# A change to a kernel

A Trainium2 kernel in raw Bass. Each change is traced through the code before it is run; then its result is given, and at the end why.

## The inputs

The reference program's inputs, by name, type and shape:

~~~text
L0_attn_a_x: float32 [4, 1024, 256]
L0_attn_a_kernel: float32 [3, 16, 256, 64]
L0_attn_a_WO: float32 [1, 1024, 256]
L0_attn_b_w_down_q: float32 [128, 256]
L0_attn_b_w_down_kv: float32 [128, 256]
L0_attn_b_w_up_q: float32 [1024, 128]
L0_attn_b_w_up_k: float32 [1024, 128]
L0_attn_b_w_up_v: float32 [1024, 128]
L0_attn_b_w_out: float32 [256, 1024]
L0_attn_b_ln_scale: float32 [256]
L0_attn_b_ln_bias: float32 [256]
L0_ffn_w1: float32 [256, 1024]
L0_ffn_b1: float32 [1024]
L0_ffn_w2: float32 [1024, 256]
L0_ffn_b2: float32 [256]
~~~

## The kernel

This version passes the check below. Parts that the changes do not touch are left out, as marked.

~~~python
from contextlib import ExitStack
import numpy as np
import concourse.bass as bass
from concourse import mybir
F32 = mybir.dt.float32
F32R = mybir.dt.float32r
ACT = mybir.ActivationFunctionType
ALU = mybir.AluOpType
AX_X = mybir.AxisListType.X
P = 128
B, S, E = 4, 1024, 256
H, D = 16, 64
FF = 1024
TILES = B * S // P
BLOCK = 512
BLOCKS = B * S // BLOCK
BT = BLOCK // P
# ... lines 18 to 20 left out
HALVES = S // BLOCK
EPS = 1e-5
PAIRS = H // 2
NPAIR = B * PAIRS
NGROUP = NPAIR * HALVES
BODIES = NPAIR // 2
assert B % 2 == 0 and PAIRS % 2 == 0 and KT == 8 and HALVES == 2
def due(t, per_body, c):
    value = t * per_body + c
    return max(value, 0) if isinstance(value, int) else value
def live(t, per_body, c, total):
    return not isinstance(t, int) or 0 <= per_body * t + c < total
# ... lines 33 to 38 left out
class BlockNorm:
    def __init__(self, nc, ctx, name, consts):
        sb = lambda n, shape: ctx.enter_context(nc.sbuf_tensor(f"{name}_{n}", shape, F32))
        sem = lambda n: ctx.enter_context(nc.semaphore(f"{name}_{n}"))
        self.consts = consts
        self.parts = sb("parts", [P, BT, 2, 3])
        self.both, self.diff, self.sq = sb("both", [P, BT, 3]), sb("diff", [P, BT]), sb("sq", [P, BT])
# ... lines 46 to 49 left out
    def stats(self, dve, t, c, src):
        for j in range(BT):
            dve.bn_stats(self.parts[:, j, :, :].rearrange("p a b -> p (a b)"), src(j)).then_inc(self.s_stats, 1)
        even, odd = self.parts[:, :, 0, :], self.parts[:, :, 1, :]
        dve.wait_ge(self.s_stats, due(t, 2 * BT, BT * (c + 1)))
        dve.tensor_tensor(self.diff[:], even[:, :, 1], odd[:, :, 1], ALU.subtract).then_inc(self.s_var, 1)
        dve.tensor_tensor(self.both[:], even, odd, ALU.add).then_inc(self.s_var, 1)
        dve.wait_ge(self.s_var, due(t, 8, 4 * c + 1))
        dve.scalar_tensor_tensor(self.sq[:], self.diff[:], 0.25, self.diff[:],
                                 ALU.mult, ALU.mult).then_inc(self.s_var, 1)
        dve.wait_ge(self.s_var, due(t, 8, 4 * c + 3))
        dve.scalar_tensor_tensor(self.var[:], self.both[:, :, 2], 1.0 / E, self.sq[:],
                                 ALU.mult, ALU.add).then_inc(self.s_var, 1)
    def power(self, pool, t, c):
        zero, eps, minus_half = self.consts
        pool.wait_ge(self.s_var, due(t, 8, 4 * (c + 1)))
        pool.tensor_tensor(self.ve[:], self.var[:], eps[:].to_broadcast([P, BT]), ALU.add).then_inc(self.s_rstd, 1)
        pool.wait_ge(self.s_rstd, due(t, 4, 2 * c + 1))
        pool.tensor_tensor(self.rstd[:], self.ve[:], minus_half[:].to_broadcast([P, BT]), ALU.pow).then_inc(self.s_rstd, 1)
    def shifts(self, dve, t, c):
        dve.wait_ge(self.s_rstd, due(t, 4, 2 * c + 2))
        dve.scalar_tensor_tensor(self.shift[:], self.both[:, :, 1], -0.5, self.rstd[:],
                                 ALU.mult, ALU.mult).then_inc(self.s_shift, 1)
# ... lines 73 to 86 left out
def transpose_block(pe, dst, h, ident, done):
    for c in range(EC):
        for j in range(BT):
            mm = pe.transpose(dst[:, c, j * P:(j + 1) * P], h[:, j, c * P:(c + 1) * P], ident[:])
        mm.then_inc(done, 1)
def store_block(eng, scratch, t, c, src, done):
    u = c % 2
    eng.dma_start(scratch[t + c // 2, :, :, u * BLOCK:(u + 1) * BLOCK].bitcast(F32),
                 src.bitcast(F32)).then_inc(done, 16)
def load_ahead(sp, scratch, ahead):
    feat, s_feat = ahead
    sp.dma_start(feat[:].bitcast(F32), scratch[0].bitcast(F32)).then_inc(s_feat, 16)
def features_a(nc, x_in, x, ident, consts, scratch, ahead):
    with ExitStack() as ctx:
        sb = lambda n, shape, dt=F32: ctx.enter_context(nc.sbuf_tensor(f"fa_{n}", shape, dt))
        sem = lambda n: ctx.enter_context(nc.semaphore(f"fa_{n}"))
# ... lines 103 to 106 left out
        s_x, s_out = [sem("s_x0"), sem("s_x1")], [sem("s_out0"), sem("s_out1")]
        s_h, s_t, s_hi, s_lo = sem("s_h"), sem("s_t"), sem("s_hi"), sem("s_lo")
        tiles = x_in.rearrange("(n p) e -> p n e", p=P)
        def dve_window(dve, t, u):
            if live(t, 2, u, BLOCKS):
                dve.wait_ge(s_x[u], due(t, 16, 16))
# ... lines 113 to 121 left out
        def lo(dve, t, c):
            for k in range(EC):
                dve.wait_ge(s_hi, due(t, 2 * EC, EC * c + k + 1))
                dve.tensor_tensor(hT[:, c % 2, 2 * k + 1, :], ps[:, c % 2, k, :],
                                  hT[:, c % 2, 2 * k, :].bitcast(F32), ALU.subtract).then_inc(s_lo, 1)
# ... lines 127 to 134 left out
        def act_window(act, t, u):
            if live(t, 2, u, BLOCKS):
                act.wait_ge(s_out[u], due(t, 16, 0))
                for k in range(EC):
                    act.wait_ge(s_t, due(t, 2 * EC, EC * u + k + 1))
                    act.activation(hT[:, u, 2 * k, :], ps[:, u, k, :], ACT.Copy).then_inc(s_hi, 1)
# ... lines 141 to 143 left out
        def sp_window(sp, t, u):
            if live(t, 2, u, BLOCKS):
                sp.wait_ge(s_x[u], due(t, 16, 0))
                sp.dma_start(x[:, bass.ds(t * 2 * BT + u * BT, BT), :],
                             tiles[:, bass.ds(t * 2 * BT + u * BT, BT), :]).then_inc(s_x[u], 16)
# ... lines 149 to 169 left out
def ffn(nc, name, x, ident, consts, w1, b1, w2, b2, out=None, inner=None):
    with ExitStack() as ctx:
        sb = lambda n, shape, dt=F32: ctx.enter_context(nc.sbuf_tensor(f"{name}_{n}", shape, dt))
        psum = lambda n, shape: ctx.enter_context(nc.psum_tensor(f"{name}_{n}", shape, F32))
        sem = lambda n: ctx.enter_context(nc.semaphore(f"{name}_{n}"))
        LAG, GR = 3, 4
# ... lines 176 to 186 left out
        py = psum("py", [P, BT, BLOCK])
# ... lines 188 to 193 left out
        if inner is not None:
            w_down, ln_affine, scratch, ahead = inner
# ... lines 196 to 208 left out
        def w1_products(pe, t, c):
# ... lines 210 to 213 left out
            cols = slice(f * P, (f + 1) * P)
            prods = [(k, w, part) for k in range(EC) for w, part in split3(w1h, w1l)]
            for i, (k, w, part) in enumerate(prods):
                mm = pe.matmul(pf[:, c % 2, :], w[:, k, cols], hT[:, b % 2, 2 * k + part, :],
                               start=i == 0, stop=i == len(prods) - 1)
            mm.then_inc(s_f, 1)
        def w2_products(pe, t, c):
# ... lines 221 to 224 left out
            for j in range(BT):
# ... lines 226 to 228 left out
                for i, (a, w) in enumerate(((gh, w2h), (gh, w2l), (gl, w2h))):
                    mm = pe.matmul(py[:, j, 0:E], a[:, c % GR, rows], w[:, f, :],
                                   start=f == 0 and i == 0, stop=f == FC - 1 and i == 2)
            mm.then_inc(s_y, 1)
        def pe_window(pe, t, u):
            for s in range(FC):
# ... lines 235 to 239 left out
                if s == 0 and inner is not None and live(t, 2, u - 2, BLOCKS):
# ... lines 241 to 244 left out
                    for which in range(2):
                        prods = [(k, w, part) for k in range(EC) for w, part in split3(wdh, wdl)]
                        for i, (k, w, part) in enumerate(prods):
                            mm = pe.matmul(pt[:, which, :], w[:, k, which, :], h2T[:, 2 * k + part, :],
                                           start=i == 0, stop=i == len(prods) - 1)
                        mm.then_inc(s_c, 1)
# ... lines 251 to 263 left out
        def act_window(act, t, u):
            for s in range(FC):
                c = FC * u + s
                if live(t, 2 * FC, c, CHUNKS):
# ... lines 268 to 274 left out
                    act.activation(gh[:, c % GR, :], g[:, c % GR, :], ACT.Copy).then_inc(s_gh, 1)
                if s == 1 and inner is not None and live(t, 2, u - 2, BLOCKS):
                    act.wait_ge(s_out, due(t, 32, 16 * (u - 2)))
                    for which in range(2):
                        act.wait_ge(s_c, due(t, 4, 2 * (u - 2) + which + 1))
                        act.activation(cT[:, 2 * which, :], pt[:, which, :], ACT.Copy).then_inc(s_chi, 1)
                if s == 2 and live(t, 2, u + 1, BLOCKS):
                    act.wait_ge(s_f, due(t, 2 * FC, FC * u))
                    for k in range(EC):
                        act.wait_ge(s_t, due(t, 2 * EC, EC * (u + 1) + k + 1))
                        act.activation(hT[:, (u + 1) % 2, 2 * k, :], pt[:, k, :], ACT.Copy).then_inc(s_hi, 1)
                if s == 6 and inner is not None and live(t, 2, u - 1, BLOCKS):
                    for k in range(EC):
                        act.wait_ge(s_t2, due(t, 2 * EC, EC * (u - 1) + k + 1))
                        act.wait_ge(s_h2lo, due(t, 2 * EC, EC * (u - 2) + k + 1))
                        act.activation(hf[:, k, :], pt[:, k, :], ACT.Identity, bias=affine[:, EC + k:EC + k + 1],
                                       scale=affine[:, k:k + 1]).then_inc(s_hf, 1)
                    for k in range(EC):
                        act.wait_ge(s_hf, due(t, 2 * EC, EC * (u - 1) + k + 1))
                        act.wait_ge(s_c, due(t, 4, 2 * (u - 1)))
                        act.activation(h2T[:, 2 * k, :], hf[:, k, :], ACT.Copy).then_inc(s_h2hi, 1)
        def dve_window(dve, t, u):
            for s in range(FC):
                c = FC * u + s - 1
                if live(t, 2 * FC, c, CHUNKS):
                    dve.wait_ge(s_gh, due(t, 2 * FC, c + 1))
                    dve.wait_ge(s_y, due(t, 2 * FC, c - GR + 1))
                    dve.tensor_tensor(gl[:, c % GR, :], g[:, c % GR, :], gh[:, c % GR, :].bitcast(F32),
                                      ALU.subtract).then_inc(s_gl, 1)
# ... lines 304 to 310 left out
                if s == 1 and inner is not None and live(t, 2, u - 2, BLOCKS):
                    for which in range(2):
                        dve.wait_ge(s_chi, due(t, 4, 2 * (u - 2) + which + 1))
                        dve.tensor_tensor(cT[:, 2 * which + 1, :], pt[:, which, :],
                                          cT[:, 2 * which, :].bitcast(F32), ALU.subtract).then_inc(s_clo, 1)
                if s == 3 and live(t, 2, u + 1, BLOCKS):
                    for k in range(EC):
                        dve.wait_ge(s_hi, due(t, 2 * EC, EC * (u + 1) + k + 1))
                        dve.tensor_tensor(hT[:, (u + 1) % 2, 2 * k + 1, :], pt[:, k, :],
                                          hT[:, (u + 1) % 2, 2 * k, :].bitcast(F32), ALU.subtract).then_inc(s_lo, 1)
                if s == LAG and live(t, 2, u - 1, BLOCKS):
# ... lines 322 to 325 left out
                    for j in range(BT):
                        dve.tensor_tensor(xnew[:, j, :], x_tile(t, u - 1, j), py[:, j, 0:E],
                                          ALU.add).then_inc(s_xa, 1)
# ... lines 329 to 344 left out
                if s == 7:
                    for k in range(EC):
                        dve.wait_ge(s_h2hi, due(t, 2 * EC, EC * (u - 1) + k + 1))
                        dve.tensor_tensor(h2T[:, 2 * k + 1, :], hf[:, k, :], h2T[:, 2 * k, :].bitcast(F32),
                                          ALU.subtract).then_inc(s_h2lo, 1)
        def pool_window(pool, t, u):
            if live(t, 2, u + 1, BLOCKS):
# ... lines 352 to 354 left out
                pool.tensor_tensor(xs, xs, b2s[:].unsqueeze(1).to_broadcast([P, BT, E]), ALU.add).then_inc(s_b, 1)
            if live(t, 2, u - 1, BLOCKS):
                dst = x[:, bass.ds(t * 2 * BT + (u - 1) * BT, BT), :]
                if inner is not None:
# ... lines 359 to 361 left out
                    pool.tensor_tensor(dst, xnew[:], xn[:], ALU.add).then_inc(s_res, 1)
# ... lines 363 to 375 left out
        def _(sp):
# ... lines 377 to 384 left out
            if out is not None:
                sp.wait_ge(s_res, 16 * BLOCKS)
            if inner is not None:
                sp.wait_ge(s_out, 2 * 16)
                load_ahead(sp, scratch, ahead)
# ... lines 390 to 395 left out
        def _(pool):
            pool.wait_ge(s_bias, 32)
            pool_window(pool, -1, 1)
            if inner is not None:
# ... lines 400 to 403 left out
                pool.tensor_tensor(flat(wdl), wdr[:], flat(wdh).bitcast(F32), ALU.subtract).then_inc(s_wds, 1)
            run_bodies(pool, pool_window, BLOCKS // 2, False)
        @block.scalar
        def _(act):
            act_window(act, -1, 1)
            for s, hi, raw in ((s_w[0], w1h, w1r), (s_w[1], w2h, w2r)):
                act.wait_ge(s, 16)
                for a, b in zip(halves(hi), halves(raw)):
                    act.activation(a, b, ACT.Copy).then_inc(s_whi, 1)
            act.wait_ge(s_bias, 32)
            if inner is not None:
                act.wait_ge(s_wd, 32)
            run_bodies(act, act_window, BLOCKS // 2, False)
            if inner is not None:
                act_window(act, BLOCKS // 2, 1)
        @block.vector
        def _(dve):
            dve_window(dve, -1, 1)
            n = 0
            for hi, lo, raw in ((w1h, w1l, w1r), (w2h, w2l, w2r)):
                for a, b, c in zip(halves(lo), halves(raw), halves(hi)):
                    n += 1
                    dve.wait_ge(s_whi, n)
                    dve.tensor_tensor(a, b, c.bitcast(F32), ALU.subtract).then_inc(s_wlo, 1)
            run_bodies(dve, dve_window, BLOCKS // 2, False)
            if inner is not None:
                dve_window(dve, BLOCKS // 2, 1)
        @block.tensor
        def _(pe):
            pe_window(pe, -1, 1)
            pe.wait_ge(s_wlo, 2)
            run_bodies(pe, pe_window, BLOCKS // 2, False)
            if inner is not None:
                pe_window(pe, BLOCKS // 2, 1)
def attention(nc, name, x, scratch, ahead, w_qk, w_v, w_out, zero, scale, rope):
    with ExitStack() as ctx:
        sb = lambda n, shape, dt=F32: ctx.enter_context(nc.sbuf_tensor(f"{name}_{n}", shape, dt))
        psum = lambda n, shape: ctx.enter_context(nc.psum_tensor(f"{name}_{n}", shape, F32))
        sem = lambda n: ctx.enter_context(nc.semaphore(f"{name}_{n}"))
        WC, VC = w_qk.shape[2] // 2, w_v.shape[2]
        VW = 2 * P
        wk_r, wk_h, wk_l = sb("wk_r", [P, WC]), sb("wk_h", [P, WC], F32R), sb("wk_l", [P, WC], F32R)
        wq_r, wq_h, wq_l = sb("wq_r", [P, WC]), sb("wq_h", [P, WC], F32R), sb("wq_l", [P, WC], F32R)
        wv_r, wv_h, wv_l = sb("wv_r", [P, VC]), sb("wv_h", [P, VC], F32R), sb("wv_l", [P, VC], F32R)
        wo = sb("wo", [P, 2, E])
        nat_h, nat_l = sb("nat_h", [P, 2, BLOCK], F32R), sb("nat_l", [P, 2, BLOCK], F32R)
        k1, k2 = sb("k1", [P, 2, 2, S], F32R), sb("k2", [P, 2, 2, S], F32R)
        q1, q2 = sb("q1", [P, 4, 2, BLOCK], F32R), sb("q2", [P, 4, 2, BLOCK], F32R)
        nmax = sb("nmax", [P, 2, 2, BT], F32R)
        p = sb("p", [P, 4, 2, 2 * BLOCK])
# ... lines 454 to 465 stand in the diff
        ps_o = psum("ps_o", [P, BLOCK])
        feat, s_feat = ahead
        s_init, s_tab = sem("s_init"), sem("s_tab")
        s_wkr, s_wqr, s_wvr, s_wor = sem("s_wkr"), sem("s_wqr"), sem("s_wvr"), sem("s_wor")
        s_wk, s_wq, s_wv = sem("s_wk"), sem("s_wq"), sem("s_wv")
        s_unit, s_nat_h, s_nat_l = sem("s_unit"), sem("s_nat_h"), sem("s_nat_l")
        s_turn = sem("s_turn")
        s_stack = [sem(f"s_stack{i}") for i in range(4)]
        s_vp, s_v, s_vmove = sem("s_vp"), sem("s_v"), sem("s_vmove")
        s_m, s_red, s_shift = sem("s_m"), sem("s_red"), sem("s_shift")
        s_s, s_exp, s_pv, s_sum = sem("s_s"), sem("s_exp"), sem("s_pv"), sem("s_sum")
        s_r, s_rb, s_rq, s_recip = sem("s_r"), sem("s_rb"), sem("s_rq"), sem("s_recip")
        s_row, s_rinv, s_oraw, s_norm = sem("s_row"), sem("s_rinv"), sem("s_oraw"), sem("s_norm")
# ... lines 479 to 487 stand in the diff
            if c % 8 == 0:
                if g % 2 == 0:
                    for half in range(2):
# ... lines 491 to 501 stand in the diff
                pe.wait_ge(s_shift, due(t, 128, 32 * (u + 1)))
            for i in range(4):
                e = 16 * u + 4 * b + i
                kt, head = 2 * b + i // 2, i % 2
                pe.wait_ge(s_exp, due(t, 64, e - (0, 3, 3, 2)[i]))
                keys = slice(kt * P, (kt + 1) * P)
                pe.matmul(ps_s[:, i % 3, :], k1[:, par, head, keys], q1[:, slot, head, :], start=True, stop=False)
                pe.matmul(ps_s[:, i % 3, :], k2[:, par, head, keys], q2[:, slot, head, :],
                          start=False, stop=True).then_inc(s_s, 1)
        def values(pe, t, w, b):
            par = (w // 2) % 2
            pe.wait_ge(s_exp, due(t, 64, 16 * w + 4 * (b + 1)))
            if b == 0:
                pe.wait_ge(s_oraw, due(t, 4, w))
                if par == 1:
                    pe.wait_ge(s_vmove, due(t, 1, w // 4 + 1))
            if par == 0:
                pe.wait_ge(s_v, due(t, 8, 8 * (w // 4) + 2 * (b + 1)))
            for i in range(2):
                kt = 2 * b + i
                for head in (i, 1 - i):
                    rows = slice(D * head, D * (head + 1))
                    mm = pe.matmul(ps_o[rows, :], v[:, par, kt, rows], p[:, b, i, head * BLOCK:(head + 1) * BLOCK],
# ... lines 525 to 560 stand in the diff
            else:
                blocks = [(c, 2 * c) for c in range(EC)]
            cols = slice(half * BLOCK, (half + 1) * BLOCK)
            prods = [(wb, fb, w, f) for wb, fb in blocks for w, f in ((w_h, 0), (w_h, 1), (w_l, 0))]
            for i, (wb, fb, w, f) in enumerate(prods):
                mm = pe.matmul(ps_t[:, 0, :], w[:, wb * P:(wb + 1) * P], feat[:, fb + f, cols],
                               start=i == 0, stop=i == len(prods) - 1)
# ... lines 568 to 584 stand in the diff
            for b in range(4):
# ... lines 586 to 608 stand in the diff
                act.wait_ge(s_unit, due(t, 8, n + 1))
# ... lines 610 to 644 stand in the diff
                    for i in range(4):
# ... lines 646 to 678 stand in the diff
            xs = tile_of(x, (body // (PAIRS // 2)) * KT + 4 * (g % 2) + 2 * half, 2)
            dve.tensor_tensor(xs, xs, ps_t[:, 1, :], ALU.add).then_inc(s_x, 1)
# ... lines 681 to 706 stand in the diff
            pool_round(pool, hi[:], raw[:], zero).then_inc(s_split, 1)
            pool.wait_ge(s_split, due(t, 2 * per_body, 2 * pair + 1))
            pool.tensor_tensor(lo[:], raw[:], hi[:].bitcast(F32), ALU.subtract).then_inc(s_split, 1)
        def pool_window(pool, t, u):
            for b in range(4):
                w, bb = (u, b - 1) if b else (u - 1, 3)
                if live(t, 4, w, NGROUP):
                    pool.wait_ge(s_exp, due(t, 64, 16 * w + 4 * (bb + 1)))
                    out = rs[:, w % 2, :]
                    if bb == 0:
                        pool.wait_ge(s_r, due(t, 8, 2 * (w - 1)))
                        pool.tensor_tensor(out, p[:, 0, 0, :], p[:, 0, 1, :], ALU.add).then_inc(s_sum, 1)
                    else:
# ... lines 720 to 738 stand in the diff
            pair, which, half = n // 4, (n % 4) // 2, n % 2
            for head in range(2):
                rows = slice(D * head, D * (head + 1)) if rope is None else slice(head, P, 2)
                hi, lo = nat_h[rows, half, :].bitcast(F32), nat_l[rows, half, :].bitcast(F32)
                if which == 0:
                    cols = slice(half * BLOCK, (half + 1) * BLOCK)
                    places = ((k1[0:D, pair % 2, head, cols], hi), (k1[D:P, pair % 2, head, cols], lo),
                              (k2[D:P, pair % 2, head, cols], hi))
                else:
                    slot = (2 * pair + half) % 4
                    places = ((q1[0:D, slot, head, :], hi), (q1[D:P, slot, head, :], hi),
# ... lines 750 to 765 stand in the diff
        def shift(sp, g, head):
            sp.dma_start(q2[0:1, g % 4, head, :].rearrange("o (p a) -> o p a", a=BT).bitcast(F32),
                         nmax[:, g % 2, head, :].bitcast(F32)).then_inc(s_shift, 16)
# ... lines 769 to 806 stand in the diff
            if u % 2 == 1 and live(t, 8, n, 4 * NPAIR):
# ... lines 808 to 815 stand in the diff
                stack(sp, n)
                stack(sp, n + 1)
        def run(eng, window):
            for u in range(4):
                window(eng, -1, u)
            for u in range(4):
                window(eng, 0, u)
            with eng.Fori(1, BODIES - 1) as t:
                for u in range(4):
                    window(eng, t, u)
            for u in range(4):
                window(eng, BODIES - 1, u)
            for u in range(3):
                window(eng, BODIES, u)
        block = ctx.enter_context(nc.Block())
# ... lines 831 to 836 stand in the diff
                sp.dma_start(sin_t[:], rope[1]).then_inc(s_tab, 16)
            sp.wait_ge(s_init, 5)
# ... lines 839 to 844 stand in the diff
            pool.wait_ge(s_init, 3)
            pool.memset(k2[0:1, :, :, :].bitcast(F32), 1.0).then_inc(s_init, 2)
            run(pool, pool_window)
        @block.vector
        def _(dve):
            if rope is not None:
                dve.wait_ge(s_tab, 32)
            run(dve, dve_window)
        @block.scalar
        def _(act):
            run(act, act_window)
        @block.tensor
        def _(pe):
            pe.wait_ge(s_init, 5)
            run(pe, pe_window)
def hybrid_stack(nc, x_in, wa_qk, wa_v, wa_out, wb_down, ln_affine, wb_qk, wb_v, wb_out, rope, w1, b1, w2, b2, out):
    feat_a = nc.dram_tensor("feat_a", [B, P, 4, S], F32R).ap()
    feat_b = nc.dram_tensor("feat_b", [B, P, 4, S], F32R).ap()
    with ExitStack() as ctx:
        feat = ctx.enter_context(nc.sbuf_tensor("feat", [P, 4, S], F32R))
        ahead_a, ahead_b = ((feat, ctx.enter_context(nc.semaphore(n))) for n in ("s_feat_a", "s_feat_b"))
        x = ctx.enter_context(nc.sbuf_tensor("x", [P, TILES, E], F32))
        ident = ctx.enter_context(nc.sbuf_tensor("ident", [P, P], F32))
        zero, eps, minus_half = (ctx.enter_context(nc.sbuf_tensor(n, [P, 1], F32))
                                 for n in ("zero", "eps", "minus_half"))
        s_id = ctx.enter_context(nc.semaphore("s_id"))
        with nc.Block() as block:
            @block.gpsimd
            def _(pool):
                pool.memset(ident[:], 0.0).then_inc(s_id, 1)
                pool.wait_ge(s_id, 1)
                pool.affine_select(out=ident[:], in_=ident[:], compare_op=ALU.not_equal, fill=1.0, base=0,
# ... lines 877 to 882 left out
        attention(nc, "a", x, feat_a, ahead_a, wa_qk, wa_v, wa_out, zero, 1.0 / (D * D * H), None)
        ffn(nc, "f1", x, ident, consts, w1, b1, w2, b2, inner=(wb_down, ln_affine, feat_b, ahead_b))
        attention(nc, "b", x, feat_b, ahead_b, wb_qk, wb_v, wb_out, zero, 1.0 / D ** 0.5, rope)
        ffn(nc, "f2", x, ident, consts, w1, b1, w2, b2, out=out)
def rope_order():
    row = np.arange(P)
    odd, dim, head = row // D, (row % D) // 2, row % 2
    return head * D + 2 * dim + odd
def rope_tables():
    inv_freq = 1.0 / 10000.0 ** (np.arange(0, D, 2, dtype=np.float32) / D)
    freqs = np.outer(np.arange(S, dtype=np.float32), inv_freq)
# ... lines 894 to 896 left out
    sign = np.where(row < D, 1.0, -1.0).astype(np.float32)
    pick = (row % D) // 2
    return np.ascontiguousarray(np.stack([cos.T[pick], sin.T[pick] * sign[:, None]]).astype(np.float32))
def kernel(**inputs):
# ... lines 901 to 903 left out
    ka = g["L0_attn_a_kernel"].reshape(3, PAIRS, 2, EC, P, D)
    wa_qk = ka[:2].transpose(1, 4, 0, 3, 2, 5).reshape(PAIRS, P, 2 * EC * P)
    wa_v = ka[2].reshape(PAIRS // 2, 4, EC, P, D).transpose(0, 3, 2, 1, 4).reshape(PAIRS // 2, P, EC * 2 * P)
    wa_out = g["L0_attn_a_WO"][0].reshape(D, PAIRS, 2, E).transpose(1, 2, 0, 3).reshape(PAIRS, P, E)
    up = {n: g["L0_attn_b_w_up_" + n].reshape(PAIRS, P, P) for n in "qkv"}
    wb_qk = np.stack([up["q"], up["k"]], 1)[:, :, rope_order()].transpose(0, 3, 1, 2).reshape(PAIRS, P, 2 * P)
    wb_v = up["v"].reshape(PAIRS // 2, 2 * P, P).transpose(0, 2, 1)
    wb_out = g["L0_attn_b_w_out"].T.reshape(PAIRS, P, E)
    down = np.stack([g["L0_attn_b_w_down_q"], g["L0_attn_b_w_down_kv"]])
    wb_down = down.reshape(2, P, EC, P).transpose(3, 2, 0, 1).reshape(P, EC * 2 * P)
    ln_affine = np.stack([g["L0_attn_b_ln_scale"], g["L0_attn_b_ln_bias"]]).reshape(2 * EC, P).T
    arrays = {
        "x_in": g["L0_attn_a_x"].reshape(B * S, E), "wa_qk": wa_qk, "wa_v": wa_v, "wa_out": wa_out,
# ... lines 917 to 928 left out
~~~

## The check

Each version is built for the chip and then run in the instruction-level simulator with its race detector on. The run must end, and the outputs must be finite and agree with the reference within bounds. A version can fail by a data race, a semaphore race, a deadlock, NaN or inf, wrong values, a read of memory that it has not written, or a refusal by the build. The simulator fills memory that was never written with NaN and refuses most reads of bytes that still belong to an earlier tile.

## Change 1, to the kernel above

~~~diff
--- before.py
+++ after.py
@@ -454,12 +454,12 @@
         rs = sb("rs", [P, 2, 2 * BLOCK])
         ones = sb("ones", [P, D])
         v, v_next = sb("v", [P, 2, KT, P]), sb("v_next", [P, KT, P])
-        o = sb("o", [P, 2, BLOCK])
+        o = sb("o", [P, 4, BLOCK])
         rb, rinv = sb("rb", [P, BLOCK]), sb("rinv", [P, BLOCK])
         rq, rqi = sb("rq", [P, 2, BT]), sb("rqi", [P, 2, BT])
         if rope is not None:
             cos_t, sin_t = sb("cos_t", [P, S]), sb("sin_t", [P, S])
-            turn = sb("turn", [P, BLOCK])
+            turn, rot = sb("turn", [P, BLOCK]), sb("rot", [P, BLOCK])
         ps_s = psum("ps_s", [P, 3, BLOCK])
         ps_x = psum("ps_x", [P, 2, BLOCK])
         ps_t = psum("ps_t", [P, 2, BLOCK])
@@ -479,9 +479,11 @@
         s_o, s_x = sem("s_o"), sem("s_x")
         SD = 16 * 6
         def units(u, b):
-            return 2 * u + 6 + b if b in (0, 1) else None
+            return {1: 2 * u + 7, 3: 2 * u + 8}.get(b)
+        def converted(u, b):
+            return {0: 2 * u + 6, 2: 2 * u + 7}.get(b)
         def v_units(u, b):
-            return 4 + 2 * (u - 2) + (b - 2) if u in (2, 3) and b in (2, 3) else None
+            return {(2, 0): 4, (2, 2): 5, (3, 0): 6, (3, 2): 7}.get((u, b))
         def maxima(pe, t, c):
             g, qi, head = c // 8, (c % 8) // 2, c % 2
             pair, slot = g // 2, g % 4
@@ -491,11 +493,10 @@
                         pe.wait_ge(s_stack[half], due(t, 2 * SD, SD * (pair + 1)))
                 pe.wait_ge(s_stack[2 + g % 2], due(t, 2 * SD, SD * (pair + 1)))
             pe.wait_ge(s_red, due(t, 32, c))
-            cols = slice(qi, BLOCK, BT)
-            pe.matmul(ps_x[:, 0, :], q1[0:D, slot, head, cols], k1[0:D, pair % 2, head, 0:BLOCK],
-                      start=True, stop=True).then_inc(s_m, 1)
-            pe.matmul(ps_x[:, 1, :], q1[D:P, slot, head, cols], k2[D:P, pair % 2, head, BLOCK:S],
-                      start=True, stop=True).then_inc(s_m, 1)
+            for half in range(2):
+                mm = pe.matmul(ps_x[:, half, :], q1[:, slot, head, qi:BLOCK:BT],
+                               k1[:, pair % 2, head, half * BLOCK:(half + 1) * BLOCK], start=True, stop=True)
+            mm.then_inc(s_m, 1)
         def scores(pe, t, u, b):
             par, slot = (u // 2) % 2, u % 4
             if b == 0:
@@ -525,36 +526,40 @@
                                    start=kt == 0, stop=kt == KT - 1)
                     if i == 1:
                         mm.then_inc(s_pv, 1)
-        def row_sums(pe, t, g):
+        def row_sums(pe, t, u):
+            g = u - 1
             pe.wait_ge(s_sum, due(t, 28, 7 * (g + 1)))
-            pe.wait_ge(s_x, due(t, 8, 2 * (g - 1)))
+            pe.wait_ge(s_x, due(t, 8, 2 * (u - 2)))
+            if u in (2, 3):
+                pe.wait_ge(s_v, due(t, 8, 8 + 4 * (u - 1)) if live(t, 1, 1, BODIES) else 0)
             for head in range(2):
                 pe.matmul(ps_t[D * head:D * (head + 1), 1, :], ones[:], rs[:, g % 2, head * BLOCK:(head + 1) * BLOCK],
                           start=True, stop=True).then_inc(s_r, 1)
-        def out_project(pe, t, g, half):
+        def out_project(pe, t, u, g, half):
             par = (g // 2) % 2
             pe.wait_ge(s_norm, due(t, 4, g + 1))
             pe.wait_ge(s_wor, due(t, 32, 16 * (g // 2 + 1)))
-            if half == 0:
-                pe.wait_ge(s_rb, due(t, 4, g + 2 if live(t, 4, g + 1, NGROUP) else g + 1))
             pe.wait_ge(s_x, due(t, 8, 2 * g + half))
+            if half == 0 and live(t, 4, g + 1, NGROUP):
+                pe.wait_ge(s_rb, due(t, 4, g + 2))
+            if half == 1 and u in (2, 3) and live(t, 1, 1, BODIES):
+                pe.wait_ge(s_v, due(t, 8, 8 + 4 * (u - 2) + 2))
             for i in range(2):
                 qi = 2 * half + i
-                mm = pe.matmul(ps_t[:, 1, i * E:(i + 1) * E], o[:, g % 2, qi * P:(qi + 1) * P], wo[:, par, :],
+                mm = pe.matmul(ps_t[:, 1, i * E:(i + 1) * E], o[:, g % 4, qi * P:(qi + 1) * P], wo[:, par, :],
                                start=True, stop=True)
             mm.then_inc(s_o, 1)
         def project_qk(pe, t, u, n):
             pair, which, half = n // 4, (n % 4) // 2, n % 2
-            if which == 0 and half == 0:
+            if n % 4 == 0:
                 pe.wait_ge(s_feat, due(t, 16, 16 * (pair // 2 + 1)))
                 pe.wait_ge(s_wk, due(t, 4, 2 * (pair + 1)))
-            if which == 1 and half == 0:
+            if n % 4 == 2:
                 pe.wait_ge(s_wq, due(t, 4, 2 * (pair + 1)))
-            pe.wait_ge(s_nat_l, due(t, 8, n))
-            if u == 3 and half == 0:
-                pe.wait_ge(s_v, due(t, 8, 8 + 4))
-            if u == 0 and half == 0:
-                pe.wait_ge(s_v, due(t, 8, 8))
+            if rope is None:
+                pe.wait_ge(s_nat_l, due(t, 8, n))
+            else:
+                pe.wait_ge(s_turn, due(t, 32, 4 * n - 1))
             w_h, w_l = (wk_h, wk_l) if which == 0 else (wq_h, wq_l)
             if rope is not None:
                 blocks = [(0, 2 - 2 * which)]
@@ -568,17 +573,16 @@
             mm.then_inc(s_unit, 1)
         def project_v(pe, t, u, n):
             if n % 4 == 0:
+                pe.wait_ge(s_feat, due(t, 16, 32))
                 pe.wait_ge(s_wv, due(t, 2, 2 * 2))
-            if n % 2 == 0:
-                pe.wait_ge(s_nat_l, due(t, 8, 2 * u + 8))
-            else:
-                pe.wait_ge(s_v, due(t, 8, 2 * n))
+            pe.wait_ge(s_x, due(t, 8, 2 * (u - 3) + 1 + n % 2))
+            pe.wait_ge(s_rb, due(t, 4, u - 1))
             blocks = [(0, 2)] if rope is not None else [(c, 2 * c) for c in range(EC)]
             prods = [(wb, fb, w, f) for wb, fb in blocks for w, f in ((wv_h, 0), (wv_h, 1), (wv_l, 0))]
             for i in range(2):
                 kt = 2 * (n % 4) + i
                 for m, (wb, fb, w, f) in enumerate(prods):
-                    mm = pe.matmul(ps_t[:, 0, i * VW:(i + 1) * VW], feat[:, fb + f, kt * P:(kt + 1) * P],
+                    mm = pe.matmul(ps_t[:, 1, i * VW:(i + 1) * VW], feat[:, fb + f, kt * P:(kt + 1) * P],
                                    w[:, wb * VW:(wb + 1) * VW], start=m == 0, stop=m == len(prods) - 1)
             mm.then_inc(s_vp, 1)
         def pe_window(pe, t, u):
@@ -586,23 +590,26 @@
                 c = 8 * (u + 1) + 2 * b + 1
                 if live(t, 32, c, 8 * NGROUP):
                     maxima(pe, t, c)
-                w, bb = (u, b - 1) if b else (u - 1, 3)
-                if live(t, 4, w, NGROUP):
-                    values(pe, t, w, bb)
-                if b == 1 and live(t, 4, u - 1, NGROUP):
-                    row_sums(pe, t, u - 1)
+                if live(t, 4, u, NGROUP):
+                    scores(pe, t, u, b)
                 if live(t, 32, c + 1, 8 * NGROUP):
                     maxima(pe, t, c + 1)
-                if live(t, 4, u, NGROUP):
-                    scores(pe, t, u, b)
+                n = v_units(u, b)
+                if n is not None and live(t, 1, 1, BODIES):
+                    project_v(pe, t, u, n)
                 n = units(u, b)
                 if n is not None and live(t, 8, n, 4 * NPAIR):
                     project_qk(pe, t, u, n)
-                n = v_units(u, b)
-                if n is not None and live(t, 1, 1, BODIES):
-                    project_v(pe, t, u, n)
-                if b >= 2 and live(t, 4, u - 2, NGROUP):
-                    out_project(pe, t, u - 2, b - 2)
+                if b == 1 and live(t, 4, u - 3, NGROUP):
+                    out_project(pe, t, u, u - 3, 1)
+                if b == 3 and live(t, 4, u - 2, NGROUP):
+                    out_project(pe, t, u, u - 2, 0)
+                w = {0: u - 1, 2: u}.get(b)
+                if w is not None and live(t, 4, w, NGROUP):
+                    values(pe, t, w, 2 - b)
+                    values(pe, t, w, 3 - b)
+                if b == 2 and live(t, 4, u - 1, NGROUP):
+                    row_sums(pe, t, u)
         def convert_hi(act, t, n):
             half, which = n % 2, (n % 4) // 2
             if rope is None:
@@ -610,35 +617,36 @@
             else:
                 act.wait_ge(s_turn, due(t, 32, 4 * (n + 1)))
             act.wait_ge(s_stack[(n + 2) % 4], due(t, 2 * SD, SD * ((n - 2) // 4 + 1)))
-            act.activation(nat_h[:, half, :], ps_t[:, 0, :], ACT.Copy,
+            act.activation(nat_h[:, half, :], ps_t[:, 0, :] if rope is None else rot[:], ACT.Copy,
                            scale=scale if which == 1 else 1.0).then_inc(s_nat_h, 1)
         def keep_v(act, t, n):
             act.wait_ge(s_vp, due(t, 4, n + 1))
             act.wait_ge(s_vmove, due(t, 1, n // 4))
             act.wait_ge(s_pv, due(t, 32, 32 * (n // 4) - 16))
             j = n % 4
-            src = ps_t[:, 0, :].rearrange("p (a b) -> p a b", b=VW)
+            src = ps_t[:, 1, :].rearrange("p (a b) -> p a b", b=VW)
             act.activation(v[:, 0, 2 * j:2 * j + 2, :], src[:, :, 0:P], ACT.Copy).then_inc(s_v, 1)
             act.activation(v_next[:, 2 * j:2 * j + 2, :], src[:, :, P:VW], ACT.Copy).then_inc(s_v, 1)
         def act_window(act, t, u):
             for b in range(4):
-                n = units(u, b - 1)
-                converting = n is not None and live(t, 8, n, 4 * NPAIR)
-                if converting and rope is None:
-                    convert_hi(act, t, n)
-                n = {(2, 3): 4, (3, 0): 5, (3, 3): 6}.get((u, b))
-                if n is not None and live(t, 1, 1, BODIES):
-                    keep_v(act, t, n)
-                if (u, b) == (0, 0) and live(t, 1, 0, BODIES):
-                    keep_v(act, t, 3)
+                if b == 1 and live(t, 4, u - 1, NGROUP):
+                    act.wait_ge(s_pv, due(t, 32, 8 * u))
+                    act.wait_ge(s_o, due(t, 8, 2 * (u - 4)))
+                    act.activation(o[:, (u - 1) % 4, :], ps_o[:], ACT.Copy).then_inc(s_oraw, 1)
+                if b == 1 and u in (2, 3) and live(t, 1, 1, BODIES):
+                    keep_v(act, t, 2 * u)
+                if b == 3 and live(t, 4, u - 1, NGROUP):
+                    act.wait_ge(s_r, due(t, 8, 2 * u))
+                    act.wait_ge(s_rinv, due(t, 128, 32 * (u - 1)))
+                    act.activation(rb[:], ps_t[:, 1, :], ACT.Copy).then_inc(s_rb, 1)
                 if (u, b) == (0, 2) and live(t, 1, 0, BODIES):
+                    if live(t, 1, 1, BODIES):
+                        act.wait_ge(s_unit, due(t, 8, 8))
+                        act.dma_start(feat[:].bitcast(F32), scratch[(t + 1) // (PAIRS // 2)].bitcast(F32)
+                                      ).then_inc(s_feat, 16)
                     act.wait_ge(s_v, due(t, 8, 8))
                     act.wait_ge(s_pv, due(t, 32, 0))
                     act.activation(v[:, 1, :, :], v_next[:], ACT.Copy).then_inc(s_vmove, 1)
-                if b == 0 and live(t, 4, u - 1, NGROUP):
-                    act.wait_ge(s_pv, due(t, 32, 8 * u))
-                    act.wait_ge(s_o, due(t, 8, 2 * (u - 2)))
-                    act.activation(o[:, (u - 1) % 2, :], ps_o[:], ACT.Copy).then_inc(s_oraw, 1)
                 if live(t, 4, u, NGROUP):
                     act.wait_ge(s_pv, due(t, 32, 8 * (u - 1) + 2 * (b + 1)))
                     act.wait_ge(s_sum, due(t, 28, 7 * (u - 1) + 2 * b + 1))
@@ -646,33 +654,36 @@
                         act.wait_ge(s_s, due(t, 64, 16 * u + 4 * b + i + 1))
                         act.activation(p[:, b, i // 2, (i % 2) * BLOCK:(i % 2 + 1) * BLOCK], ps_s[:, i % 3, :],
                                        ACT.Exp).then_inc(s_exp, 1)
-                if converting and rope is not None:
-                    convert_hi(act, t, units(u, b - 1))
-                if b == 1 and live(t, 4, u - 1, NGROUP):
-                    act.wait_ge(s_r, due(t, 8, 2 * u))
-                    act.wait_ge(s_rinv, due(t, 128, 32 * (u - 1)))
-                    act.activation(rb[:], ps_t[:, 1, :], ACT.Copy).then_inc(s_rb, 1)
+                if b == 2 and u in (2, 3) and live(t, 1, 1, BODIES):
+                    keep_v(act, t, 2 * u + 1)
+                n = converted(u, b)
+                if n is not None and live(t, 8, n, 4 * NPAIR):
+                    convert_hi(act, t, n)
         def reduce(dve, t, c):
             g, qi, head = c // 8, (c % 8) // 2, c % 2
-            dve.wait_ge(s_m, due(t, 64, 2 * (c + 1)))
+            dve.wait_ge(s_m, due(t, 32, c + 1))
             if c % 8 == 0:
                 dve.wait_ge(s_shift, due(t, 128, 32 * (g - 1)))
             dve.reduce_max(nmax[:, g % 2, head, qi:qi + 1], ps_x[:].rearrange("p a b -> p (a b)"), AX_X,
                            negate=True).then_inc(s_red, 1)
-        def rotate(dve, t, n):
+        def rotate_odd(dve, t, n):
             cols = slice((n % 2) * BLOCK, (n % 2 + 1) * BLOCK)
             dve.wait_ge(s_unit, due(t, 8, n + 1))
+            dve.wait_ge(s_turn, due(t, 32, 4 * n))
             dve.tensor_tensor(turn[0:D, :], ps_t[D:P, 0, :], sin_t[D:P, cols], ALU.mult).then_inc(s_turn, 1)
             dve.tensor_tensor(turn[D:P, :], ps_t[0:D, 0, :], sin_t[0:D, cols], ALU.mult).then_inc(s_turn, 1)
-            dve.wait_ge(s_turn, due(t, 32, 4 * n + 2))
-            dve.tensor_tensor(ps_t[:, 0, :], ps_t[:, 0, :], cos_t[:, cols], ALU.mult).then_inc(s_turn, 1)
+        def rotate_even(dve, t, n):
+            cols = slice((n % 2) * BLOCK, (n % 2 + 1) * BLOCK)
+            dve.wait_ge(s_nat_l, due(t, 8, n))
+            dve.tensor_tensor(rot[:], ps_t[:, 0, :], cos_t[:, cols], ALU.mult).then_inc(s_turn, 1)
             dve.wait_ge(s_turn, due(t, 32, 4 * n + 3))
-            dve.tensor_tensor(ps_t[:, 0, :], ps_t[:, 0, :], turn[:], ALU.add).then_inc(s_turn, 1)
+            dve.tensor_tensor(rot[:], rot[:], turn[:], ALU.add).then_inc(s_turn, 1)
         def convert_lo(dve, t, n):
             half, which = n % 2, (n % 4) // 2
             dve.wait_ge(s_nat_h, due(t, 8, n + 1))
-            dve.scalar_tensor_tensor(nat_l[:, half, :], ps_t[:, 0, :], scale if which == 1 else 1.0,
-                                     nat_h[:, half, :].bitcast(F32), ALU.mult, ALU.subtract).then_inc(s_nat_l, 1)
+            dve.scalar_tensor_tensor(nat_l[:, half, :], ps_t[:, 0, :] if rope is None else rot[:],
+                                     scale if which == 1 else 1.0, nat_h[:, half, :].bitcast(F32),
+                                     ALU.mult, ALU.subtract).then_inc(s_nat_l, 1)
         def add_out(dve, t, g, half):
             dve.wait_ge(s_o, due(t, 8, 2 * g + half + 1))
             body = t + g // 4
@@ -681,26 +692,24 @@
         def dve_window(dve, t, u):
             for b in range(4):
                 c = 8 * (u + 1) + 2 * b + 1
-                n = units(u, b - 1)
+                n = converted(u, b)
                 converting = n is not None and live(t, 8, n, 4 * NPAIR)
                 if live(t, 32, c, 8 * NGROUP):
                     reduce(dve, t, c)
-                if b == 3 and live(t, 4, u - 1, NGROUP):
-                    dve.wait_ge(s_rq, due(t, 128, 32 * u))
-                    dve.wait_ge(s_row, due(t, 128, 32 * (u - 1)))
+                if b in (0, 2) and live(t, 4, u - 3, NGROUP):
+                    add_out(dve, t, u - 3, b // 2)
+                if b == 0 and live(t, 4, u - 2, NGROUP):
+                    dve.wait_ge(s_rq, due(t, 128, 32 * (u - 1)))
+                    dve.wait_ge(s_row, due(t, 128, 32 * (u - 2)))
                     dve.reciprocal(rqi[:], rq[:]).then_inc(s_recip, 1)
                 if converting and rope is not None:
-                    rotate(dve, t, n)
-                if converting and rope is None:
-                    convert_lo(dve, t, n)
+                    rotate_odd(dve, t, n)
                 if live(t, 32, c + 1, 8 * NGROUP):
                     reduce(dve, t, c + 1)
                 if converting and rope is not None:
+                    rotate_even(dve, t, n)
+                if converting:
                     convert_lo(dve, t, n)
-                if b == 3 and live(t, 4, u - 2, NGROUP):
-                    add_out(dve, t, u - 2, 0)
-                if b == 0 and live(t, 4, u - 3, NGROUP):
-                    add_out(dve, t, u - 3, 1)
         def split(pool, t, raw, hi, lo, s_raw, s_used, used, s_split, pair, per_body):
             pool.wait_ge(s_raw, due(t, 16 * per_body, 16 * (pair + 1)))
             pool.wait_ge(s_used, used)
@@ -720,19 +729,19 @@
                         for i in range(2):
                             pool.wait_ge(s_sum, due(t, 28, 7 * w + 2 * bb - 1 + i))
                             pool.tensor_tensor(out, out, p[:, bb, i, :], ALU.add).then_inc(s_sum, 1)
-                if b == 0 and live(t, 4, u - 2, NGROUP):
+                if b == 2 and live(t, 4, u - 2, NGROUP):
                     g = u - 2
                     pool.wait_ge(s_rinv, due(t, 128, 32 * (g + 1)))
                     pool.wait_ge(s_oraw, due(t, 4, g + 1))
-                    pool.tensor_tensor(o[:, g % 2, :], o[:, g % 2, :], rinv[:], ALU.mult).then_inc(s_norm, 1)
-                if b == 1:
+                    pool.tensor_tensor(o[:, g % 4, :], o[:, g % 4, :], rinv[:], ALU.mult).then_inc(s_norm, 1)
+                if b == 1 and u == 1 and live(t, 1, 1, BODIES):
+                    split(pool, t, wv_r, wv_h, wv_l, s_wvr, s_vp, due(t, 4, 4), s_wv, 1, 1)
+                if b == 2 and u % 2 == 1 and live(t, 2, (u + 5) // 2, NPAIR):
+                    pair = (u + 5) // 2
+                    split(pool, t, wk_r, wk_h, wk_l, s_wkr, s_unit, due(t, 8, 4 * pair - 2), s_wk, pair, 2)
+                if b == 2 and u % 2 == 0 and live(t, 2, 2 + u // 2, NPAIR):
                     pair = 2 + u // 2
-                    if u % 2 == 0 and live(t, 2, pair, NPAIR):
-                        split(pool, t, wk_r, wk_h, wk_l, s_wkr, s_unit, due(t, 8, 4 * pair - 2), s_wk, pair, 2)
-                    if u % 2 == 1 and live(t, 2, pair, NPAIR):
-                        split(pool, t, wq_r, wq_h, wq_l, s_wqr, s_unit, due(t, 8, 4 * pair), s_wq, pair, 2)
-                    if u == 1 and live(t, 1, 1, BODIES):
-                        split(pool, t, wv_r, wv_h, wv_l, s_wvr, s_vp, due(t, 4, 4), s_wv, 1, 1)
+                    split(pool, t, wq_r, wq_h, wq_l, s_wqr, s_unit, due(t, 8, 4 * pair), s_wq, pair, 2)
         def source_of(t, pair):
             return ((t + pair // 2) % (PAIRS // 2)) * 2 + pair % 2
         def stack(sp, n):
@@ -750,16 +759,6 @@
                               (q2[D:P, slot, head, :], lo))
                 for dst, src in places:
                     sp.dma_start(dst.bitcast(F32), src).then_inc(s_stack[n % 4], 16)
-        def sums_to_rows(sp, t, g):
-            sp.wait_ge(s_rb, due(t, 4, g + 1))
-            for head in range(2):
-                sp.dma_start(rq[:, head, :], rb[D * head:D * head + 1, :].rearrange("o (p a) -> o p a", a=BT)
-                             ).then_inc(s_rq, 16)
-        def sums_to_row(sp, t, g):
-            sp.wait_ge(s_recip, due(t, 4, g + 1))
-            sp.dma_start(rb[0:1, :].rearrange("o (p a) -> o p a", a=BT), rqi[:, 0, :]).then_inc(s_row, 16)
-            sp.wait_ge(s_norm, due(t, 4, g))
-            sp.dma_start(rb[D:D + 1, :].rearrange("o (p a) -> o p a", a=BT), rqi[:, 1, :]).then_inc(s_row, 16)
         def spread(sp, head):
             sp.dma_start(rinv[D * head:D * (head + 1), :],
                          rb[D * head:D * head + 1, :].unsqueeze(1).to_broadcast([1, D, BLOCK])).then_inc(s_rinv, 16)
@@ -769,38 +768,42 @@
         def sp_window(sp, t, u):
             n = 2 * u + 6
             if live(t, 4, u - 2, NGROUP):
+                sp.wait_ge(s_recip, due(t, 4, u - 1))
+                sp.dma_start(rb[0:1, :].rearrange("o (p a) -> o p a", a=BT), rqi[:, 0, :]).then_inc(s_row, 16)
+                sp.wait_ge(s_norm, due(t, 4, u - 2))
+                sp.dma_start(rb[D:D + 1, :].rearrange("o (p a) -> o p a", a=BT), rqi[:, 1, :]).then_inc(s_row, 16)
+            if u % 2 == 0 and live(t, 8, n, 4 * NPAIR):
+                sp.wait_ge(s_nat_l, due(t, 8, n + 1))
+                stack(sp, n)
+            if live(t, 4, u - 2, NGROUP):
                 sp.wait_ge(s_row, due(t, 128, 32 * (u - 1)))
                 spread(sp, 0)
-            if u % 2 == 0 and live(t, 2, 2 + u // 2, NPAIR):
-                sp.wait_ge(s_wq, due(t, 4, 4 + u))
+            if u % 2 == 1 and live(t, 2, (u + 5) // 2, NPAIR):
+                sp.wait_ge(s_wq, due(t, 4, u + 5))
             if live(t, 4, u - 2, NGROUP):
                 spread(sp, 1)
-            if u % 2 == 0 and live(t, 2, 2 + u // 2, NPAIR):
-                sp.dma_start(wq_r[:], w_qk[source_of(t, 2 + u // 2), :, 0:WC]).then_inc(s_wqr, 16)
-            if u % 2 == 0 and live(t, 2, u // 2, NPAIR):
+            if u % 2 == 1 and live(t, 2, (u + 5) // 2, NPAIR):
+                sp.dma_start(wq_r[:], w_qk[source_of(t, (u + 5) // 2), :, 0:WC]).then_inc(s_wqr, 16)
+            if u % 2 == 1 and live(t, 2, u // 2, NPAIR):
                 source = source_of(t, u // 2)
-                sp.wait_ge(s_o, due(t, 8, 2 * u - 4))
+                sp.wait_ge(s_o, due(t, 8, 2 * (u - 1) - 4))
                 sp.dma_start(wo[:, (u // 2) % 2, :], w_out[source]).then_inc(s_wor, 16)
-            if u % 2 == 1 and live(t, 2, (u + 5) // 2, NPAIR):
-                source = source_of(t, (u + 5) // 2)
-                sp.wait_ge(s_wk, due(t, 4, u + 5))
+            if u % 2 == 0 and live(t, 2, 3 + u // 2, NPAIR):
+                source = source_of(t, 3 + u // 2)
+                sp.wait_ge(s_wk, due(t, 4, u + 6))
                 sp.dma_start(wk_r[:], w_qk[source, :, WC:2 * WC]).then_inc(s_wkr, 16)
             if u == 2 and live(t, 1, 2, BODIES):
                 source = (t + 2) % (PAIRS // 2)
                 sp.wait_ge(s_wv, due(t, 2, 4))
                 sp.dma_start(wv_r[:], w_v[source]).then_inc(s_wvr, 16)
-            if u % 2 == 0 and live(t, 8, n, 4 * NPAIR):
-                sp.wait_ge(s_nat_l, due(t, 8, n + 1))
-                stack(sp, n)
             if live(t, 4, u - 1, NGROUP):
-                sums_to_rows(sp, t, u - 1)
-            if u % 2 == 0 and live(t, 8, n, 4 * NPAIR):
+                sp.wait_ge(s_rb, due(t, 4, u))
+                for head in range(2):
+                    sp.dma_start(rq[:, head, :], rb[D * head:D * head + 1, :].rearrange("o (p a) -> o p a", a=BT)
+                                 ).then_inc(s_rq, 16)
+            if u % 2 == 0 and live(t, 8, n + 1, 4 * NPAIR):
                 sp.wait_ge(s_nat_l, due(t, 8, n + 2))
                 stack(sp, n + 1)
-            if u == 0 and live(t, 1, 1, BODIES) and live(t, 1, 0, BODIES):
-                source = (t + 1) // (PAIRS // 2)
-                sp.wait_ge(s_unit, due(t, 8, 8))
-                sp.dma_start(feat[:].bitcast(F32), scratch[source].bitcast(F32)).then_inc(s_feat, 16)
             if live(t, 4, u + 1, NGROUP):
                 sp.wait_ge(s_red, due(t, 32, 8 * (u + 2)))
                 shift(sp, u + 1, 0)
@@ -808,8 +811,6 @@
                 sp.wait_ge(s_nat_l, due(t, 8, n + 2))
             if live(t, 4, u + 1, NGROUP):
                 shift(sp, u + 1, 1)
-            if live(t, 4, u - 1, NGROUP):
-                sums_to_row(sp, t, u - 1)
             if u % 2 == 1 and live(t, 4, u, NGROUP):
                 sp.wait_ge(s_s, due(t, 64, 16 * (u + 1)))
             if u % 2 == 1 and live(t, 8, n, 4 * NPAIR):
@@ -831,6 +832,7 @@
         @block.sync
         def _(sp):
             sp.dma_start(wk_r[:], w_qk[0, :, WC:2 * WC]).then_inc(s_wkr, 16)
+            sp.dma_start(wq_r[:], w_qk[0, :, 0:WC]).then_inc(s_wqr, 16)
             sp.dma_start(wv_r[:], w_v[0]).then_inc(s_wvr, 16)
             if rope is not None:
                 sp.dma_start(cos_t[:], rope[0]).then_inc(s_tab, 16)
@@ -839,6 +841,7 @@
             run(sp, sp_window)
         @block.gpsimd
         def _(pool):
+            split(pool, 0, wk_r, wk_h, wk_l, s_wkr, s_unit, 0, s_wk, 0, 2)
             pool.memset(ones[:], 1.0).then_inc(s_init, 1)
             pool.memset(k2[0:D, :, :, :].bitcast(F32), 0.0).then_inc(s_init, 1)
             pool.memset(q2[0:D, :, :, :].bitcast(F32), 0.0).then_inc(s_init, 1)
~~~

### Trace

1. Hunks in order.
- `o` goes from 2 to 4 slots and `rot` is added.
- `units`, `converted` and `v_units` get new slots.
- `maxima` contracts over 128 rows and increments `s_m` once per trip.
- `row_sums` and `out_project` get new `s_x`, `s_rb` and `s_v` waits.
- `project_qk` waits on `s_nat_l` or `s_turn`. It loses its `s_v` waits.
- `project_v` moves from `ps_t[:, 0]` to `ps_t[:, 1]` and loses its `s_nat_l` and `s_v` waits.
- `pe_window` is reordered.
- The ACT window is reordered; `keep_v` reads bank 1 and ACT issues the `feat` DMA.
- `rotate` is split into odd and even parts that write `rot`.
- The DVE, Pool and SP windows are reordered, with early loads of `wq_r` and an early split of `wk_r`.

2. Space, attention "b", bytes per partition.
- `x` 32768, `feat` 16384, `ident` 512: 49664.
- wk and wq 3072, wv 3072, `wo` 2048, nat 8192: 66048.
- k1/k2 32768, q1/q2 32768, `p` 32768: 164352.
- `rs` 8192, `ones` 256, `v` and `v_next` 12288, `o` 8192: 193280.
- `rb` and `rinv` 4096, tables 8192, `turn` and `rot` 4096: 209664.
- `nmax`, `rq`, `rqi` and the constants add about 140, giving about 209800.
The Trainium skill's SBUF page gives about 208 KiB usable, which is 212992. The printed tensors fit with about 3 KiB over. PSUM stays at 3+2+2+1 = 8 banks.

3. `maxima`: are the operands and the count consistent? `q1` holds hi in both halves and `k1` holds hi and lo, so the product is q_hi·(k_hi+k_lo), a valid shift estimate. The two matmuls write separate banks of `ps_x`, and `mm.then_inc(s_m, 1)` rides on the second. The tensor-engine page states that MATMULs complete in program order. `reduce` waits for `c + 1` at 32 per body, which matches 32 trips.

4. `rot` and `turn`: `rotate_odd` waits for `s_turn` 4n, so the earlier add has read `turn`. `rotate_even` waits for `s_nat_l` n, so both conversions have read `rot`. The add waits for 4n+3, the third increment of unit n. The next PE unit waits for 4n-1 = 4(n-1)+3, after the last read of bank 0. Bank 0 is closed by these lines.

5. Weights at start-up. The `wk` pair 0 split runs on Pool before the memsets, with `s_wkr` fed by SP's first DMA. At t=-1, `wq` pair 0 is split at u=0 b=2 and pair 1 at u=2. `wk` pair 1 loads at SP u=0 after `s_wk` reaches -4+6 = 2, and its split at u=1 waits for `s_unit` 2, met by units 0 and 1 (PE u=0 b=3, u=1 b=1). No cycle appears.

6. Bank 1 of `ps_t` in a middle trip. PE order in window u is V even (b=0, u=2,3), O(u-3,1) (b=1), V odd (b=2), R(u-1) (b=2), O(u-2,0) (b=3).
- V even waits for `s_x` 2(u-3)+1, the add of O(u-3,0).
- O(u-3,1) waits for `s_v` 8+4(u-2)+2. At u=2 that is 10, exactly after `keep_v(4)`.
- V odd waits for `s_x` 2(u-3)+2, the add of O(u-3,1).
- R waits for `s_v` 12 at u=2, after `keep_v(5)`.
So in steady state V odd follows the V even read only through O(u-3,1). What happens where O is not live?

7. Prologue, t=-1, u=2. `live(t, 1, 1, BODIES)` is 0 <= 0, so V units 4 and 5 run. `live(t, 4, u - 3, NGROUP)` is -5, so O(u-3,1) is skipped. `live(t, 4, u - 1, NGROUP)` is -3, so R is skipped. The `s_v` waits go with both. For V unit 5 the remaining waits are `pe.wait_ge(s_x, due(t, 8, 2 * (u - 3) + 1 + n % 2))` = -8-2+2, clamped to 0, and `pe.wait_ge(s_rb, due(t, 4, u - 1))` = -4+1, clamped to 0. The `s_feat` and `s_wv` waits apply only to n % 4 == 0. The removed line `pe.wait_ge(s_v, due(t, 8, 2 * n))` was the one that tied V odd to `keep_v` of V even.

8. Does something between them on PE order it anyway? At b=1 PE runs unit 2·2+7-8 = 3. In attention "a" it waits for `s_nat_l` 3, the conversion of unit 2. ACT converts unit 2 at u=2 b=0 (`converted` gives 10-8 = 2), the last action of that b. `keep_v(act, t, 4)` follows at b=1. So `s_nat_l` 3 precedes `keep_v(4)` and proves nothing about it. Maxima at b=1 and b=2 are not live: c is 27-32 and 29-32. Scores and values are not live. PE may therefore start V unit 5 in `ps_t[:, 1, :]` while ACT is still reading unit 4 from the same 512 columns with `act.activation(v[:, 0, 2 * j:2 * j + 2, :], src[:, :, 0:P], ACT.Copy)` and the copy to `v_next`. Those reads wait only for `s_vp` 1 (due(-1, 4, 5)); the other two waits clamp to 0.

9. V unit 6 at u=3 b=0: PE has passed unit 4 at u=2 b=3, which in "a" needs `s_nat_l` 4. ACT converts unit 3 at u=2 b=2, after `keep_v(5)` on the FIFO ACT queue, so that pair is ordered in "a". V unit 7 at u=3 b=2 repeats the gap: unit 5 waits for `s_nat_l` 5, unit 4 is converted at ACT u=3 b=0, and `keep_v(6)` comes at b=1. In attention "b" the `s_turn` waits are even weaker.

10. Remaining places. `o` has four slots, and the ACT copy waits for `s_o` 2(u-4), both halves of group u-5, the previous user of slot (u-1) % 4. The `feat` load on ACT waits for `s_unit` 8, unit 7, which PE issues after V unit 7, so the old features are finished with. Neither is a fault. Is step 8 harmless because values would settle? If V unit 5 lands first, `v` would hold the wrong tiles; but the missing order itself is a conflict on one PSUM bank between PE write and ACT read, which the PSUM page lists as a collision.

11. Weighing: build space and operands look acceptable and no deadlock was found. The missing order arises in the first body's prologue of attention "a", before any output. The detector is expected to report PE's write of V unit 5 against ACT's read of V unit 4 in bank 1 of `ps_t`. Wrong values would only be a consequence. The forecast is a data race.

Verdict before the run: it fails with a data race (chance of passing: 6 in 100).

### Result

The version failed with a data race.

~~~text
PsumBankConflict: PSUM bank conflict (core 0): PE WRITE(a_ps_t) and the earlier Activation READ(a_ps_t) both use PSUM bank 6, partitions 0-31, and nothing orders them: the earlier instruction is Activation instruction #29 and engine PE is only synchronized with Activation instructions through #27.
Prior Instruction I-2056 : ACT Activation out=[dt.float32@a_v_next_set:[[1024, 128], [1, 256]]] in=[dt.float32@a_ps_t_set+640:[[1024, 128], [256, 2], [1, 128]], 0, 1, 0] func=ActivationFunctionType.Copy  update:S[a_s_v]++1
Current Instruction I-3057 :  PE Matmult wait:S[a_s_rb]>=0 out=[dt.float32@a_ps_t_set+512:[[1024, 128], [1, 256]]] in=[dt.float32r@a_wv_h_set:[[512, 128], [1, 256]], dt.float32r@feat_set+256:[[4096, 128], [1, 128]]] start_tensor_calc=True stop_tensor_calc=False tile_size=(128, 128) tile_position=(0, 0) 
~~~

## Trying a fix

Steps 7 and 8 found it: `feat_set+256` is V unit 5 (kt 2), and Activation #29 is the `a_v_next` copy of unit 4 in bank 6, beyond #27. PE needs `s_v` at 2n before each V unit; this also covers step 9's unit 7.

~~~diff
--- before.py
+++ after.py
@@ -578,4 +578,5 @@
             pe.wait_ge(s_x, due(t, 8, 2 * (u - 3) + 1 + n % 2))
             pe.wait_ge(s_rb, due(t, 4, u - 1))
+            pe.wait_ge(s_v, due(t, 8, 2 * n))
             blocks = [(0, 2)] if rope is not None else [(c, 2 * c) for c in range(EC)]
             prods = [(wb, fb, w, f) for wb, fb in blocks for w, f in ((wv_h, 0), (wv_h, 1), (wv_l, 0))]
~~~

Each body adds eight to `s_v`, so 8t + 2n counts both copies of every earlier V unit; at t=-1 units 4 to 7 wait for 0, 2, 4 and 6. Each `keep_v` stands on ACT ahead of anything that needs the later V unit, so no cycle is expected. R(0) is ordered by `s_sum` behind exponentials that follow the last prologue copy. A second fault in the reordered windows remains possible, but the recount of the counts found none. A pass is likely. Chance of passing: 84 in 100.

The patched version passed the check.

The run confirms the patched order in the simulator; it was not run on a chip. The patch cures the fault: each V unit now waits for both copies of every earlier unit. It keeps the move to bank 1 and gives up only the unsafe overlap in the prologue; in later trips the order already existed. No run tested unit 7 alone, so that gap rests on reading the code.

## Why change 1 failed

The deciding rule is that two engines may not touch one PSUM bank in the same 32-partition quadrant unordered. The Trainium skill's PSUM page says that overlapping accesses raise `PSUM_COLLISION` and that a colliding read mostly gets wrong data, so a chip is exposed too. Before the change, `pe.wait_ge(s_v, due(t, 8, 2 * n))` held back the odd V units, and `s_nat_l` the even ones.

The trace in hindsight. The trace's forecast was right. Steps 7 and 8 decided it: zero waits for V unit 5, and an `s_nat_l` wait that stops before `keep_v(4)`.

Step 6 is false in "only through O(u-3,1)". With scores live, `pe.wait_ge(s_exp, due(t, 64, e - (0, 3, 3, 2)[i]))` at b=2, i=0 needs 16u+8 exponentials, and ACT issues those of b=1 after `keep_v(2u)`. That orders t=0, u=2, where group -1 is also skipped.

Step 1 is false in one line as well: of the waits it lists for `row_sums` and `out_project`, only the `s_v` waits are new. The `s_x` wait of `row_sums` keeps its value, since g is u-1, that of `out_project` is unchanged, and its `s_rb` wait only loses the case where group g+1 is not live. Its line on `rotate` is also inexact: only `rotate_even` writes `rot`, while `rotate_odd` writes `turn`.

The result settles the doubt over V unit 5. The gap that step 9 finds for V unit 7 was not shown by a run of its own; the patched version closes it with `s_v` due 6.

To carry over. When a change drops a producer's direct wait on the previous reader of its bank or buffer, evaluate the remaining waits in every kind of trip, and above all in the prologue, where due values can clamp to 0 and the stages carrying the indirect order may not be live.
